# A change to a kernel

A Trainium2 kernel in Tile for eight cores. Each change is traced through the code before it is run; then its result is given, and at the end why.

## The inputs

From the reference program:

~~~python
kernel_name = 'mk_conv_preact_d2_conv_nchw192_1a3352'
~~~

The reference program's inputs, by name, type and shape, before any split over the cores:

~~~text
x: bfloat16 [32, 192, 56, 56]
L0_conv_W1: bfloat16 [256, 192]
L0_conv_b1: bfloat16 [256]
L0_conv_Wv: bfloat16 [256, 192]
L0_conv_bv: bfloat16 [256]
L0_conv_W2: bfloat16 [192, 256]
L0_conv_b2: bfloat16 [192]
L0_conv_alpha: bfloat16 [1]
L0_conv_beta: bfloat16 [1]
L1_conv_qkv_w: bfloat16 [576, 192]
L1_conv_qkv_b: bfloat16 [576]
L1_conv_proj_w: bfloat16 [192, 192]
L1_conv_proj_b: bfloat16 [192]
L1_conv_bias_table: bfloat16 [49, 6]
~~~

## The kernel

This version passes the check below. Parts that the changes do not touch are left out, as marked.

~~~python
import numpy as np
import concourse.bass as bass
import concourse.tile as tile
from concourse import mybir
from concourse.replica_groups import get_cc_xor_peer_info
F32 = mybir.dt.float32
BF = mybir.dt.bfloat16
AF = mybir.ActivationFunctionType
OP = mybir.AluOpType
AX = mybir.AxisListType
NI = 4
C = 192
HW = 56
PX = HW * HW
GROUPS = [list(range(8))]
def input_shard_spec():
    return {"x": (("core_a", "core_b", "hbm"), None, None, None)}
def yx(ap):
    return ap.rearrange("c (y x) -> c y x", x=HW)
class K:
    pass
def setup(k):
# ... lines 23 to 25 left out
    ident = cp.tile([128, 128], BF, name="ident")
# ... lines 27 to 29 left out
    G = cp.tile([96, 96], F32, name="G")
# ... lines 31 to 35 left out
    hm = cp.tile([128, 2, 4, 8, 4], BF, name="hm")
    nc.gpsimd.memset(hm[:], 0.0)
    hs = cp.tile([128, 2, 8], BF, name="hs")
    nc.gpsimd.memset(hs[:], 0.0)
    BO = cp.tile([128, 128], F32, name="BO")
# ... lines 41 to 48 left out
    ones = cp.tile([128, 32], BF, name="ones")
    nc.gpsimd.memset(ones[:], 1.0)
    k.ones = ones
    k.fill = k.wload.tile([128, 512], BF, name="fill")
    nc.vector.memset(k.fill[:], 0.0)
    k.ones128 = cp.tile([128, 1], BF, name="ones128")
    nc.gpsimd.memset(k.ones128[:], 1.0)
    left = cp.tile([112, 4], F32, name="left")
# ... lines 57 to 59 left out
    lr = cp.tile([112, 2], F32, name="lr")
    nc.vector.tensor_reduce(out=lr[:, 0:1], in_=left[:], axis=AX.X, op=OP.add)
    nc.vector.tensor_scalar(out=lr[:, 1:2], in0=lr[:, 0:1], scalar1=-1.0, scalar2=1.0, op0=OP.mult, op1=OP.add)
    PI = cp.tile([112, 7, 4], BF, name="PI")
# ... lines 64 to 68 left out
    k.PI = cp.tile([112, 7, 8, 4], BF, name="PIh")
    nc.gpsimd.tensor_copy(out=k.PI[:], in_=PI[:].unsqueeze(2).broadcast_to([112, 7, 8, 4]))
def setup_weights(k):
    nc, ins = k.nc, k.ins
    cp, ps, ident = k.const, k.ps0, k.ident
    def load_cast_col(name, dram_ap, shape):
        t = cp.tile(shape, BF, name=name + "_b")
        nc.sync.dma_start(out=t[:], in_=dram_ap)
        f = cp.tile(shape, F32, name=name)
        nc.vector.tensor_copy(out=f[:], in_=t[:])
        return f
    W1n = cp.tile([128, 2, 193], BF, name="W1n")
    nc.sync.dma_start(out=W1n[:, :, 0:192], in_=ins["L0_conv_W1"].rearrange("(t d) c -> d t c", t=2))
    with nc.allow_non_contiguous_dma(reason="bias columns"):
# ... lines 83 to 85 left out
        qb = cp.tile([128, 4], BF, name="qkb_b")
# ... lines 87 to 90 left out
        k.qkb = cp.tile([128, 4], F32, name="qkb")
        nc.vector.tensor_copy(out=k.qkb[:], in_=qb[:])
        k.pb = load_cast_col("pb", ins["L1_conv_proj_b"].rearrange("(t d) -> d t", t=2), [96, 2])
        ab = cp.tile([112, 2], BF, name="ab_b")
        nc.sync.dma_start(out=ab[:, 0:1], in_=ins["L0_conv_alpha"].unsqueeze(0).broadcast_to([112, 1]))
        nc.sync.dma_start(out=ab[:, 1:2], in_=ins["L0_conv_beta"].unsqueeze(0).broadcast_to([112, 1]))
        k.nab = cp.tile([112, 2], F32, name="nab")
# ... lines 98 to 100 left out
    def transposed(name, src, n_out, n_in, step, dst_p, dst_t, brow=None):
        nt = n_out // step
        nat = wl.tile([step, nt, n_in], BF, name=name + "_n")
        nc.sync.dma_start(out=nat[:], in_=src.rearrange("(t d) c -> d t c", t=nt))
        rows = dst_p + (1 if brow is not None else 0)
        T = cp.tile([rows, dst_t, n_out], BF, name=name)
        for ct in range(dst_t):
            for t0 in range(0, nt, 4):
                n = min(4, nt - t0)
                pt = ps.tile([dst_p, 4, step], BF, name="tp", tag="m")
# ... lines 111 to 113 left out
        if brow is not None:
            nc.sync.dma_start(out=T[dst_p:dst_p + 1, dst_t - 1, :], in_=brow.unsqueeze(0))
        return T
    k.W1T = transposed("W1T", ins["L0_conv_W1"], 256, 192, 128, 96, 2, ins["L0_conv_b1"])
    k.WvT = transposed("WvT", ins["L0_conv_Wv"], 256, 192, 128, 96, 2, ins["L0_conv_bv"])
    k.W2T = transposed("W2T", ins["L0_conv_W2"], 192, 256, 96, 128, 2)
    k.qkvT = transposed("qkvT", ins["L1_conv_qkv_w"], 576, 192, 96, 96, 2, ins["L1_conv_qkv_b"])
    k.wC = cp.tile([96, 2, 128], BF, name="wC")
    nc.vector.tensor_copy(out=k.wC[:, :, 0:64], in_=k.qkvT[0:96, :, 128:192])
    nc.vector.tensor_copy(out=k.wC[:, :, 64:128], in_=k.qkvT[0:96, :, 320:384])
    pn = wl.tile([96, 2, 192], BF, name="pw_n")
    nc.sync.dma_start(out=pn[:], in_=ins["L1_conv_proj_w"].rearrange("(t d) c -> d t c", t=2))
    k.pT = cp.tile([128, 2, 192], BF, name="pT")
    nc.vector.memset(k.pT[:], 0.0)
    for c, w in ((0, 128), (1, 64)):
        pt = ps.tile([128, 2, 96], BF, name="tp", tag="m")
# ... lines 130 to 132 left out
WIDE = 22
LV = 32
UROW = 14 * LV
CLS = [(4, 18), (1, 20), (1, 20), (0, 18)]
QX0 = [0, 11, 25, 38]
def setup_mask(k):
# ... lines 139 to 141 left out
    Te = k.Te = cp.tile([6, 49], F32, name="Te")
    nc.scalar.activation(out=Te[:], in_=Tn[:], func=AF.Exp)
    B = wl.tile([6, 7, 14, LV], BF, name="B")
    nc.gpsimd.memset(B[:], 0.0)
# ... lines 146 to 149 left out
    Z = wl.tile([6, UROW], BF, name="Z")
    nc.gpsimd.memset(Z[:], 0.0)
    n = 6 * 21 * UROW
    D = k.dram.tile([LV + n], BF, name="Dmask")
# ... lines 154 to 158 left out
    k.W = W = wl.tile([112, 14, 6, WIDE], BF, name="W")
# ... lines 160 to 164 left out
def split_mask(k):
    nc, cp, W = k.nc, k.const, k.W
    k.Mk = []
    for j in (0, 1, 3):
        e0, w = CLS[j]
        M = cp.tile([112, 6, 14, w], BF, name="Mk%d" % j)
        for h in range(6):
            if True:
                nc.gpsimd.tensor_copy(out=M[:, h], in_=W[:, :, h, e0:e0 + w])
        k.Mk.append(M)
    k.Mk = [k.Mk[0], k.Mk[1], k.Mk[1], k.Mk[2]]
def strip(s):
    return max(0, 8 * s - 3), min(HW, 8 * s + 5)
def krows(t):
    return max(0, 8 * t - 3), min(HW, 8 * t + 11)
def av_pieces(s):
    r0, r1 = strip(s)
    for t in (s - 1, s):
        if 0 <= t < 7:
            a, b = krows(t)
            a, b = max(a, r0), min(b, r1)
            for j in range(4):
                yield t, j, a, b
def setup_pad(k):
    nc = k.nc
    cp = k.const
    k.padr = {s: cp.tile([128, 2, strip(s)[1] - strip(s)[0], HW], BF, name="padr%d" % s) for s in (0, 7)}
    k.pade = cp.tile([128, 2, 2, 3], BF, name="pade")
    tot = cp.tile([128, 2], F32, name="padtot")
    ones = cp.tile([112, 32], BF, name="ones_late")
    nc.vector.memset(ones[:], 1.0)
    nc.vector.tensor_tensor(out=ones[0:96, 0:1], in0=k.mv, in1=k.mv, op=OP.is_equal)
    for ct in range(2):
        heads = [(32 * h, h) for h in range(4)] if ct == 0 else [(64, 4), (96, 5)]
# ... lines 199 to 203 left out
        for s in (3, 0, 7):
            r0, r1 = strip(s)
            den = k.psd.tile([128, r1 - r0, HW], F32, name="dpad", tag="d")
            for g, h in heads:
                first = True
                for t, j, a, b in av_pieces(s):
                    w = CLS[j][1]
                    q = QX0[j]
                    o = 8 * t - 3
                    nc.tensor.matmul(den[g:g + 32, a - r0:b - r0, q:q + w], lhsT=ones[:],
                                     rhs=k.Mk[j][:, h, a - o:b - o, :], start=first, stop=True, skip_group_check=True)
                    first = False
            if s == 3:
                nc.scalar.copy(out=tot[lo:, ct:ct + 1], in_=den[lo:, 4, 28:29])
            if s in (0, 7):
                nc.scalar.activation(out=k.padr[s][lo:, ct], in_=den[lo:], func=AF.Identity, scale=-1.0, bias=tot[lo:, ct:ct + 1])
            else:
                for e in range(2):
                    nc.scalar.activation(out=k.pade[lo:, ct, e, :], in_=den[lo:, 4, 53 * e:53 * e + 3], func=AF.Identity, scale=-1.0, bias=tot[lo:, ct:ct + 1])
def group_norm(k, x, xn, order):
    nc, sm = k.nc, k.small
    st = sm.tile([96, 2, 7, 6], F32, name="gst")
    mv = sm.tile([96, 2, 2], F32, name="gmv")
    for ct in range(2):
        for q in range(7):
            nc.vector.bn_stats(out=st[:, ct, q, :], in_=x[:, ct, 448 * q:448 * q + 448])
            yield
        nc.vector.bn_aggr(out=mv[:, ct, :], in_=st[:, ct])
        if ct == 0:
            k.mv = mv[:, 0, 0:1]
    me = sm.tile([96, 2, 2], F32, name="gme")
# ... lines 235 to 238 left out
    pg = k.b([96, 2, 2], F32, "pg")
    nc.tensor.matmul(pg[:].rearrange("p a b -> p (a b)"), lhsT=k.G[:], rhs=me[:].rearrange("p a b -> p (a b)"), start=True, stop=True)
    k.me = me[:, 0, 0:1]
    yield
    ge = sm.tile([96, 2, 2], F32, name="gge")
    nc.vector.tensor_copy(out=ge[:], in_=pg[:])
    va = sm.tile([96, 2], F32, name="gva")
# ... lines 246 to 249 left out
    rs = sm.tile([96, 2], F32, name="grs")
    nc.scalar.activation(out=rs[:], in_=va[:], func=AF.Ln)
    nc.scalar.activation(out=rs[:], in_=rs[:], func=AF.Exp, scale=-0.5)
    yield
    nb = sm.tile([96, 2], F32, name="gnb")
# ... lines 255 to 258 left out
    for ct in range(2):
        for dst, src in order(xn[0:96, ct, :], x[:, ct, :]):
            if k.starting and n % 2 == 0:
                nc.vector.tensor_scalar(out=dst, in0=src, scalar1=rs[:, ct:ct + 1], scalar2=nb[:, ct:ct + 1], op0=OP.mult, op1=OP.add)
            elif k.starting and n % 4 == 1:
                nc.scalar.activation(out=dst, in_=src, func=AF.Identity, scale=rs[:, ct:ct + 1], bias=nb[:, ct:ct + 1])
            else:
                nc.gpsimd.tensor_scalar(out=dst, in0=src, scalar1=rs[:, ct:ct + 1], scalar2=nb[:, ct:ct + 1], op0=OP.mult, op1=OP.add)
            n += 1
            yield
    k.st = st
def warm_up(k, after, n, cols=512):
    p, w = after.shape
    k.nc.vector.tensor_copy(out=k.fill[0:p, 0:w], in_=after)
    o = k.b([128, 512], F32, "warm")
    for _ in range(n):
        k.nc.tensor.matmul(o[:, 0:cols], lhsT=k.ident[:], rhs=k.fill[:, 0:cols], start=True, stop=True)
def region_order(xn, x):
    v = xn.rearrange("c (j r y x) -> c j r y x", r=4, y=4, x=28)
    for r in range(4):
        ry, rx = r // 2, r % 2
        yield v[:, :, r], yx(x)[:, 28 * ry:28 * ry + 28, 28 * rx:28 * rx + 28].rearrange("c (j y) x -> c j y x", y=4)
def block_order(xn, x):
    v = xn.rearrange("c (t j y x) -> c t j y x", j=4, y=8, x=14)
    for j in range(4):
        yield v[:, :, j], x.rearrange("c (t y x) -> c t y x", y=8, x=HW)[:, :, :, 14 * j:14 * j + 14]
def load(k, i):
    x = k.xp.tile([96, 2, PX], BF, name="x")
    src = k.ins["x"][i].rearrange("(t c) h w -> c t (h w)", t=2)
    for ct in range(2):
        k.nc.sync.dma_start(out=x[:, ct, :], in_=src[:, ct, :])
    return x
def split_hi_lo(k, src, hi, lo):
    k.nc.vector.tensor_copy(out=hi, in_=src)
    k.nc.vector.tensor_sub(out=lo, in0=src, in1=hi)
def together(*gens):
    gens = list(gens)
    while gens:
        for g in list(gens):
            if next(g, gens) is gens:
                gens.remove(g)
            else:
                yield
def layer0(k, i, x, xn):
    nc, sm = k.nc, k.small
    yield from group_norm(k, x, xn, region_order)
    def chunk(ct, r, j):
        p = 97 if ct else 96
        return xn[0:p, ct, 448 * j + 112 * r:448 * j + 112 * r + 112]
    k.phase = ""
    xT = k.xT
# ... lines 310 to 320 left out
    def gather_T(lhs, alloc):
        o = alloc([128, 193], F32, "gT")
        for r in range(4):
            for j in range(7):
                nc.tensor.matmul(o[32 * r:32 * r + 32, :], lhsT=lhs(j, r), rhs=xT[:, j, r, 0:193], start=(j == 0), stop=(j == 6))
        return o
    def back(src, dst, alloc):
        o = alloc([97, 2, 128], BF, "bk")
        nc.tensor.transpose(o[0:96, 0, :], src[:, 0:96], k.ident[:])
        nc.tensor.transpose(o[0:97, 1, :], src[:, 96:193], k.ident[:])
        yield
        nc.vector.tensor_copy(out=dst[0:96, 0, :], in_=o[0:96, 0, :])
        nc.vector.tensor_copy(out=dst[0:97, 1, :], in_=o[0:97, 1, :])
        yield
    C2 = sm.tile([97, 2, 4, 2, 32], BF, name="C2")
    poolf = sm.tile([128, 193], F32, name="poolf")
    rn = sm.tile([112, 7, 4, 8], F32, name="rn")
    def proj_d(W, rhs, n, name, alloc):
        o = alloc([128, 2, n], F32, name)
        for dt in range(2):
            for ct in range(2):
                w = 97 if ct else 96
                nc.tensor.matmul(o[:, dt, :], lhsT=W[0:w, ct, 128 * dt:128 * dt + 128], rhs=rhs[0:w, ct, :], start=(ct == 0), stop=(ct == 1))
        return o
    def norms():
        for j in range(7):
            sq = k.sqp.tile([128, 2, 448], BF, name="sq")
            for dt in range(2):
                o = k.b([128, 448], F32, "xq")
                if k.starting and dt == 0 and j < 3:
                    nc.tensor.matmul(o[:], lhsT=k.ident[:], rhs=k.fill[:, 0:448], start=True, stop=True)
                for ct in range(2):
                    nc.tensor.matmul(o[:], lhsT=k.W1T[0:96, ct, 128 * dt:128 * dt + 128], rhs=xn[0:96, ct, 448 * j:448 * j + 448], start=(ct == 0), stop=(ct == 1))
                yield
                nc.scalar.activation(out=sq[:, dt, :], in_=o[:], func=AF.Square, bias=k.b1[:, dt:dt + 1])
                yield
            ssq = k.b([112, 4, 8], F32, "ssq")
# ... lines 358 to 362 left out
    def centers():
        pp = gather_T(lambda j, r: k.PI[:, j].rearrange("p h m -> p (h m)"), k.c)
        yield
        nc.vector.tensor_scalar(out=poolf[:], in0=pp[:], scalar1=1.0 / 196, scalar2=None, op0=OP.mult)
        poolb = sm.tile([128, 193], BF, name="poolb", tag="tb")
        nc.vector.tensor_copy(out=poolb[:], in_=poolf[:])
        yield
        poolh = sm.tile([97, 2, 128], BF, name="poolh", tag="th")
        yield from back(poolb, poolh, k.c)
        pool = poolh[:].rearrange("p t (r h m) -> p t r h m", r=4, h=8)[:, :, :, 0, :]
        cq = proj_d(k.W1T, pool, 16, "cq", k.c)
        yield
        cqs = sm.tile([128, 2, 16], F32, name="cqs")
        nc.vector.tensor_copy(out=cqs[:], in_=cq[:])
        csq = sm.tile([128, 2, 16], F32, name="csq")
        nc.vector.tensor_mul(out=csq[:], in0=cqs[:], in1=cqs[:])
        yield
        cnp = k.c([128, 32], F32, "cnp")
        nc.tensor.matmul(cnp[:], lhsT=k.BO[:], rhs=csq[:].rearrange("p a b -> p (a b)"), start=True, stop=True)
        yield
        cr = sm.tile([128, 32], F32, name="cr")
        nc.vector.tensor_scalar(out=cr[:], in0=cnp[:], scalar1=1e-24, scalar2=None, op0=OP.max)
        yield
        nc.scalar.activation(out=cr[:], in_=cr[:], func=AF.Ln, scale=65536.0)
        nc.scalar.activation(out=cr[:], in_=cr[:], func=AF.Exp, scale=-0.5, bias=k.l256[:])
        yield
        cn = sm.tile([128, 2, 16], F32, name="cn")
        nc.vector.tensor_mul(out=cn[:].rearrange("p a b -> p (a b)"), in0=cqs[:].rearrange("p a b -> p (a b)"), in1=cr[:])
        cb = sm.tile([128, 2, 4, 8, 4], F32, name="cb")
# ... lines 392 to 395 left out
        ch = sm.tile([128, 2, 128], BF, name="ch", tag="c1")
        cl = sm.tile([128, 2, 128], BF, name="cl")
# ... lines 398 to 415 left out
    rn = rn[:].rearrange("p j r h -> p (j r h)")
    nc.scalar.activation(out=rn, in_=rn, func=AF.Ln, scale=65536.0)
    nc.scalar.activation(out=rn, in_=rn, func=AF.Exp, scale=-0.5, bias=k.l256[0:112])
    yield
    k.phase = ""
    sg = k.simp.tile([112, 224, 4], F32, name="sg")
    mx = sm.tile([112, 224], F32, name="mx")
    eqt = k.simp.tile([128, 896], BF, name="eqt", tag="e")
    mk = k.simp.tile([112, 224, 4], BF, name="mk")
    acc = sm.tile([112, 224], BF, name="acc")
    sim = k.simp.tile([112, 7, 4, 32], BF, name="sim")
    def assign(a, b):
        s = sg[:, a:b, :]
        sf = s.rearrange("p a m -> p (a m)")
        nc.scalar.activation(out=sf, in_=sf, func=AF.Exp, scale=k.nab[:, 0:1], bias=k.nab[:, 1:2])
        yield
        nc.vector.tensor_scalar(out=sf, in0=sf, scalar1=1e19, scalar2=1.0, op0=OP.min, op1=OP.add)
        yield
        nc.scalar.activation(out=sf, in_=sf, func=AF.Ln)
        nc.scalar.activation(out=sf, in_=sf, func=AF.Exp, scale=-1.0)
        yield
        nc.vector.tensor_reduce(out=mx[:, a:b], in_=s, axis=AX.X, op=OP.max)
# ... lines 438 to 451 left out
    for j0, j1 in ((0, 2), (2, 4), (4, 6), (6, 7)):
        S = k.b([112, j1 - j0, 4, 2, 32], F32, "S0")
# ... lines 454 to 474 left out
    yield
    pa = gather_T(lambda j, r: sim[:, j, r, :], k.b)
    yield
    agb = sm.tile([128, 193], BF, name="agb", tag="tb")
    nc.vector.tensor_add(out=agb[:], in0=pa[:], in1=poolf[:])
    yield
    ag = sm.tile([97, 2, 128], BF, name="ag", tag="th")
    yield from back(agb, ag, k.b)
    pn = k.b([128, 1], F32, "pn")
    for j in range(7):
        nc.tensor.matmul(pn[:], lhsT=mkv[:, j, :], rhs=k.ones[0:112, 0:1], start=(j == 0), stop=(j == 6))
    yield
    rc = sm.tile([128, 1], F32, name="rc")
# ... lines 488 to 492 left out
    avm = sm.tile([128, 2, 128], BF, name="avm", tag="c1")
# ... lines 494 to 504 left out
    simt = k.simp.tile([128, 896], BF, name="simt", tag="e")
# ... lines 506 to 516 left out
    for ct in range(2):
        for ry, j0, j1, rx in ((a, b, c, d) for a in range(2) for b, c in ((0, 4), (4, 7)) for d in range(2)):
# ... lines 519 to 523 left out
            o = k.b([96, n, 28], F32, "o0")
            nc.tensor.matmul(o[:].rearrange("p a b -> p (a b)"), lhsT=k.Zr[:, r, 96 * ct:96 * ct + 96], rhs=simT[:, j0:j1].rearrange("p a b -> p (a b)"), start=True, stop=not act)
            if act:
                nc.tensor.matmul(o[:], lhsT=k.ident[0:96, 0:96], rhs=xv, start=False, stop=True)
            yield
            if act:
                nc.scalar.activation(out=xv, in_=o[:], func=AF.Identity, bias=k.b2[:, ct:ct + 1])
            else:
                nc.vector.scalar_tensor_tensor(out=xv, in0=o[:], scalar=k.b2[:, ct:ct + 1], in1=xv, op0=OP.add, op1=OP.add)
            yield
def background(k):
    for i in range(NI):
        xn = k.xn[(2 * i) % 3]
        k.phase = "dve"
# ... lines 538 to 540 left out
        for _ in group_norm(k, k.xs[i], xn, block_order):
            if saves:
                ct, q = saves.pop(0)
                dst = k.X1[:, ct, 64 * i + 8 * q:64 * i + 8 * q + 8, :].rearrange("p y x -> p (y x)")
                k.nc.sync.dma_start(out=dst, in_=k.xs[i][:, ct, 448 * q:448 * q + 448])
# ... lines 546 to 549 left out
def on_act(k):
    k.turn += {"act": 0.1, "dve": 0.9, "dve2": 0.9, "mid": 0.5, "": 0.5}[k.phase]
    if k.turn >= 1:
        k.turn -= 1
        return True
    return False
def qkv_uses(k, i, qk=(), v=()):
    nc = k.nc
    xn = k.xn[(2 * i + 1) % 3]
    def use(w, t, evs, raster=False):
        box = []
        def mm():
            o = k.f([128, 448], F32, "qkp")
            box.append(o)
            for ct in range(2):
                rhs = xn[0:96, ct, 448 * t:448 * t + 448]
                d = o[:]
                if raster:
                    rhs = rhs.rearrange("c (j y x) -> c y j x", j=4, x=14)
                    d = d.rearrange("c (y j x) -> c y j x", j=4, x=14)
                nc.tensor.matmul(d, lhsT=w(ct), rhs=rhs, start=(ct == 0), stop=(ct == 1))
        def ev():
            for e in evs:
                e(box[0])
        return mm, ev
    def act_bias(dst, p, c, shape=None):
        def e(o):
            src = o[p] if shape is None else shape(o[p])
            if on_act(k):
                nc.scalar.activation(out=dst, in_=src, func=AF.Identity, bias=k.qkb[p, c:c + 1])
            else:
                nc.vector.tensor_scalar(out=dst, in0=src, scalar1=k.qkb[p, c:c + 1], scalar2=None, op0=OP.add)
        return e
    vec_bias = act_bias
    full, lo, hi = slice(0, 128), slice(0, 64), slice(64, 128)
    def spread(kt, kz, heads, c):
        def e(o):
            for h in heads:
                g = 32 * (h % 4)
                s = g + (64 if c else 0)
                nc.sync.dma_start(out=kz[g:g + 32, h, :], in_=kt[s:s + 32, c, :])
        return e
    def q_c(t):
        dst = k.qC[lo, 448 * t:448 * t + 448].rearrange("c (y j x) -> c y j x", j=4, x=14)
        return act_bias(dst, lo, 2, lambda o: o.rearrange("c (j y x) -> c y j x", j=4, x=14))
    for t in qk:
        kt = k.kp.tile([128, 2, 448], BF, name="kt")
        kz = k.kz[k.nkz % 3]
        k.nkz += 1
        k.kt[i, t] = kz
        yield use(lambda ct: k.qkvT[0:96, ct, 192:320], t, [vec_bias(kt[:, 0, :], full, 1), spread(kt, kz, range(4), 0)])
        yield use(lambda ct: k.wC[:, ct, :], t, [q_c(t), vec_bias(kt[hi, 1, :], hi, 2), spread(kt, kz, (4, 5), 1)])
        yield use(lambda ct: k.qkvT[0:96, ct, 0:128], t, [act_bias(k.qA[:, 448 * t:448 * t + 448], full, 0)], True)
    for t in v:
        V = k.Vp.tile([112, 4, 192], BF, name="V")
        k.V[i, t] = V
        for j0 in (0, 2):
            box = []
            def mm(j0=j0, box=box):
                o = k.f([112, 2, 192], F32, "vp")
                box.append(o)
                for jj in range(2):
                    j = j0 + jj
                    for ct in range(2):
                        w = 97 if ct else 96
                        kb = xn[0:w, ct, 448 * t + 112 * j:448 * t + 112 * j + 112]
                        nc.tensor.matmul(o[:, jj, :], lhsT=kb, rhs=k.qkvT[0:w, ct, 384:576], start=(ct == 0), stop=(ct == 1))
            def ev(j0=j0, box=box, V=V):
                if not on_act(k):
                    nc.vector.tensor_copy(out=V[:, j0:j0 + 2, :], in_=box[0][:])
                else:
                    nc.scalar.copy(out=V[:, j0:j0 + 2, :], in_=box[0][:])
            yield mm, ev
SCALE = 32 ** -0.5
def av_steps(k, i, s, fq):
    nc = k.nc
    r0, r1 = strip(s)
    R = r1 - r0
    n = R * HW
    x = k.xs[i]
    st = {}
    pieces = list(av_pieces(s))
    flat = lambda t: t.rearrange("p a b -> p (a b)")
    def pads(dst, ct):
        if s in (0, 7):
            nc.tensor.matmul(flat(dst[:]), lhsT=k.ident[:], rhs=flat(k.padr[s][:, ct]), start=True, stop=True, skip_group_check=True)
        else:
            for e in range(2):
                nc.tensor.matmul(dst[:, :, 53 * e:53 * e + 3], lhsT=k.ident[:], rhs=k.pade[:, ct, e, :].unsqueeze(1).broadcast_to([128, R, 3]), start=(e == 0), stop=True, skip_group_check=True)
    def piece(m, half):
        t, j, a, b = pieces[m]
        k.mask(i, t, j)
        w = CLS[j][1]
        q0 = QX0[j]
        base = krows(t)[0]
        P = k.P[i, t, j]
        V = k.V[i, t]
        heads = range(4) if half == 0 else (4, 5)
        for h in heads:
            g = 32 * (h if half == 0 else h - 4)
            rhs = P[:, h, (a - base) * w:(b - base) * w]
            nc.tensor.matmul(st["num"][g:g + 32, a - r0:b - r0, q0:q0 + w], lhsT=V[:, j, 32 * h:32 * h + 32], rhs=rhs,
                             start=(m == 0 and half == 0), stop=True, skip_group_check=True)
        for h in heads:
            g = 32 * (h if half == 0 else h - 2)
            rhs = P[:, h, (a - base) * w:(b - base) * w]
            nc.tensor.matmul(st["den"][g:g + 32, a - r0:b - r0, q0:q0 + w], lhsT=k.ones[0:112, :], rhs=rhs, start=False, stop=True, skip_group_check=True)
    def begin_a():
        st["den"] = k.nd([128, R, HW], "den")
        st["num"] = k.nd([128, R, HW], "num")
        st["at"] = k.at[k.nat % 2]
        k.nat += 1
        pads(st["den"], 0)
    def begin_b():
        st["den"] = st["num"] = k.nd([128, R, HW], "numden")
        pads(st["den"], 1)
    def rcp_a():
        rd = st["rd"] = k.rdp.tile([128, 448], F32, name="rd")
        nc.scalar.activation(out=rd[:, 0:n], in_=flat(st["den"][:]), func=AF.Ln)
        nc.scalar.activation(out=rd[:, 0:n], in_=rd[:, 0:n], func=AF.Exp, scale=-1.0, accum_out=k.es[:, 336 + 8 * i + s:337 + 8 * i + s])
    def rcp_b():
        rd = st["rd"] = k.rdp.tile([128, 448], F32, name="rd")
        nc.scalar.activation(out=rd[0:64, 0:n], in_=flat(st["den"][64:128]), func=AF.Ln)
        nc.scalar.activation(out=rd[0:64, 0:n], in_=rd[0:64, 0:n], func=AF.Exp, scale=-1.0, accum_out=k.es[0:64, 368 + 8 * i + s:369 + 8 * i + s])
    def mul(half):
        p = slice(0, 64 if half else 128)
        nc.vector.tensor_mul(out=st["at"][p, half, 0:n], in0=flat(st["num"][p]), in1=st["rd"][p, 0:n])
    def proj(co):
        box = []
        def mm():
            o = k.f([96, 448], F32, "pr")
            box.append(o)
            for ct in range(2):
                nc.tensor.matmul(o[:, 0:n], lhsT=k.pT[:, ct, 96 * co:96 * co + 96], rhs=st["at"][:, ct, 0:n], start=(ct == 0), stop=(ct == 1))
        def ev():
            xv = x[:, co, r0 * HW:r1 * HW]
            nc.vector.scalar_tensor_tensor(out=xv, in0=box[0][:, 0:n], scalar=k.pb[:, co:co + 1], in1=xv, op0=OP.add, op1=OP.add)
            if co == 1:
                k.strip_done(i, s)
        return mm, ev
    def finish():
        mul(1)
        fq.append(proj(0))
        fq.append(proj(1))
    def burst(half, m0):
        def e():
            if m0 == 0:
                (begin_b if half else begin_a)()
            for m in range(m0, min(m0 + 4, len(pieces))):
                piece(m, half)
        return e
    A = [burst(0, m) for m in range(0, len(pieces), 4)]
    B = [burst(1, m) for m in range(0, len(pieces), 4)]
    return [None] + A + [None, rcp_a, lambda: mul(0)] + B + [None, rcp_b, finish]
def attention(k):
    nc = k.nc
    slots = [(i, t, j, hp) for i in range(NI) for t in range(7) for j in range(4) for hp in range(3)]
    N = len(slots)
    fq, av = [], []
    pend = []
    later = []
    masked = set()
    S = {}
    k.P, k.V, k.kt = {}, {}, {}
    k.nat = 0
    def fstep():
        if pend:
            pend.pop()()
        if fq:
            mm, ev = fq.pop(0)
            mm()
            pend.append(ev)
    def fflush():
        while pend or fq:
            fstep()
    def emit_s(n):
# ... lines 726 to 729 left out
        if hp == 0:
            k.P[i, t, j] = k.Pp.tile([112, 6, 14 * w], BF, name="P", tag="P%d" % w)
        S[n] = k.ps_s.tile([112, 2, 512], F32, name="S")
        q = (k.qA if hp < 2 else k.qC)[:]
        for hh in range(2):
            kb = k.kt[i, t][:, 2 * hp + hh, 112 * j:112 * j + 112]
            qb = yx(q)[:, a:b, QX0[j]:QX0[j] + w]
            nc.tensor.matmul(S[n][:, hh, 0:m], lhsT=kb, rhs=qb, start=True, stop=True)
    def emit_exp(n):
        i, t, j, hp = slots[n]
        a, b = krows(t)
        m = (b - a) * CLS[j][1]
        nc.scalar.activation(out=k.P[i, t, j][:, 2 * hp:2 * hp + 2, 0:m], in_=S.pop(n)[:, :, 0:m], func=AF.Exp, scale=SCALE, accum_out=k.es[0:112, n:n + 1])
    def mask(i, t, j):
        if (i, t, j) in masked:
            return
        masked.add((i, t, j))
        a, b = krows(t)
        o = a - (8 * t - 3)
        P = k.P[i, t, j]
        m = (b - a) * CLS[j][1]
        mk = k.Mk[j][:, :, o:o + b - a, :].rearrange("p h b e -> p h (b e)")
        eng = nc.gpsimd if i < NI - 1 and j in (1, 2) and (j == 1 or t not in (0, 6)) else nc.vector
        eng.tensor_tensor(out=P[:, :, 0:m], in0=P[:, :, 0:m], in1=mk, op=OP.mult)
    k.mask = mask
    def strip_done(i, s):
        cuts = k.cuts(i)
        if s in cuts:
            c = cuts.index(s)
            r0 = strip(cuts[c - 1])[1] if c else 0
            later.append([8 if i < NI - 1 else 6 if s in (4, 5) else 2, lambda: send(k, i, r0, strip(s)[1], later)])
    k.strip_done = strip_done
    fq += qkv_uses(k, 0, (0, 1), (0,))
    fflush()
    hold = k.small.tile([96, 1], F32, name="ghold")
    nc.gpsimd.tensor_tensor(out=hold[:], in0=k.st[:, 1, 6, 0:1], in1=k.qA[0:96, 0:1], op=OP.mult)
    steps_done = 0
    emit_s(0)
    for n in range(N):
        i, t, j, hp = slots[n]
        pos = n % 12
        if pos == 0:
            av += av_steps(k, i, t - 1, fq) if t else (av_steps(k, i - 1, 6, fq) + av_steps(k, i - 1, 7, fq) if i else [])
            total = len(av)
            gone = 0
            if t < 6:
                fq += qkv_uses(k, i, (t + 2,) if t < 5 else (), (t + 1,))
            elif i + 1 < NI:
                while k.ready < i + 2:
                    next(k.bg)
                fq += qkv_uses(k, i + 1, (0, 1), (0,))
        if pos == 11:
            while len(fq) > 2 or (pend and fq):
                fstep()
        if n + 1 < N:
            if pos == 11 and (slots[n + 1][0], slots[n + 1][1]) not in k.kt:
                fflush()
            emit_s(n + 1)
        emit_exp(n)
        if hp == 1 and n > 2:
            pi, pt, pj, _ = slots[n - 2]
            mask(pi, pt, pj)
        fstep()
        want = total * (pos + 1) // 12
        while gone < want:
            one = av.pop(0)
            gone += 1
            if one:
                one()
        if len(fq) > 10 - pos:
            fstep()
        goal = NB * ((n + 1) / 66 if n < 66 else 1 + (n - 65) / 84)
        while steps_done < goal:
            steps_done += 1
            if next(k.bg, "end") == "end":
                steps_done = 1e9
        run_later(later, 1)
    for s in (6, 7):
        for one in av_steps(k, NI - 1, s, fq):
            if one:
                one()
        fflush()
    while later:
        run_later(later, 1)
NB = 188
LEAD = 50
def run_later(later, n):
    for one in list(later):
        one[0] -= n
        if one[0] <= 0:
            later.remove(one)
            one[1]()
def pieces_of_image(k, i):
    r0 = 0
    for s in k.cuts(i):
        yield i, r0, strip(s)[1]
        r0 = strip(s)[1]
def send(k, i, r0, r1, later):
    nc = k.nc
    every, sem = k.every[i, r0]
    if i == NI - 1 and r0 >= strip(4)[0]:
        if r0 >= strip(6)[0]:
            k.final.append((i, r0, r1))
        else:
            send_to_first(k, [(i, r0, r1)])
            later.append([4, lambda: store_pieces(k, [(i, r0, r1)])])
        return
    inc = k.cc.remote_dma_broadcast_einops(every[:], k.xs[i][:, :, r0 * HW:r1 * HW], remote_sem=sem, repeat="R p t f -> S R t p f")
    k.cc.wait_inc(sem, inc, acquire=[every[:]])
    def store():
        out = k.out.rearrange("(r i) c h w -> i r c (h w)", i=NI)[i]
        nc.sync.dma_start(out=out[:, :, r0 * HW:r1 * HW], in_=every[:].rearrange("r t p f -> r (t p) f"), cond=k.first)
    later.append([10 if i < NI - 1 else 3, store])
    if r1 == HW and i + 3 < NI:
        later.append([24, lambda: k.xs.append(load(k, i + 3))])
def send_to_first(k, pcs):
    nc, cc = k.nc, k.cc
    for arm in k.tc.SwitchCoreId([mybir.EngineType.Pool], n=128):
# ... lines 848 to 850 left out
        for i, r0, r1 in pcs:
            every, sem = k.every[i, r0]
            for ct in range(2):
                cc.remote_dma(every[rank, ct], k.xs[i][:, ct, r0 * HW:r1 * HW], remote_sem=sem, pid=to.peer_pid,
                              routing_id=to.peer_routing_id, dma_engine_mask=to.peer_dma_mask)
        if rank == 0:
# ... lines 857 to 860 left out
def store_pieces(k, pcs):
    nc = k.nc
    for i, r0, r1 in pcs:
        every, sem = k.every[i, r0]
        out = k.out.rearrange("(r i) c h w -> i r c (h w)", i=NI)[i]
        nc.sync.dma_start(out=out[:, :, r0 * HW:r1 * HW], in_=every[:].rearrange("r t p f -> r (t p) f"), cond=k.first)
LIMIT = 2.0 ** 50
def check_range(k):
# ... lines 869 to 875 left out
    n = k.small.tile([128, 1], F32, name="okn")
    nc.vector.tensor_reduce(out=n[:], in_=k.oks[:], axis=AX.X, op=OP.add)
    nb = k.small.tile([128, 2], BF, name="okb")
    nc.vector.tensor_copy(out=nb[:, 0:1], in_=n[:])
    nc.vector.tensor_copy(out=nb[:, 1:2], in_=n[:])
    o = k.f([1, 2], F32, "okp")
    nc.tensor.matmul(o[:], lhsT=k.ones128[:], rhs=nb[:], start=True, stop=True)
    c = k.small.tile([1, 1], mybir.dt.int32, name="okc")
    nc.vector.tensor_copy(out=c[:], in_=o[0:1, 0:1])
    return nc.values_load(c[0:1, 0:1], min_val=0, max_val=1024)
def raster_order(xn, x):
    yield xn, x
def guarded(k):
    from contextlib import ExitStack
    nc, tc, ins = k.nc, k.tc, k.ins
    PS = bass.MemoryType.PSUM
    with ExitStack() as es:
        pool = lambda name, bufs, **kw: es.enter_context(tc.tile_pool(name=name, bufs=bufs, **kw))
        cp = pool("g_const", 1)
        tmp = tc.tile_pool(name="g_tmp", bufs=1)
        tp = tmp.__enter__()
        pp = pool("g_ps", 1, space=PS)
        k.b = lambda shape, dt, name: pp.tile(shape, dt, name=name, tag="gn")
        WW = 62
        XP = k.dram.tile([97, 2, 64 * NI + 8, WW], BF, name="g_xp")
        Y = k.dram.tile([96, 2, 64 * NI, HW], BF, name="g_y")
        T = tp.tile([6, 49], BF, name="g_T")
        nc.sync.dma_start(out=T[:], in_=ins["L1_conv_bias_table"].rearrange("i h -> h i"))
        B = tp.tile([6, 21, 14, LV], BF, name="g_B")
# ... lines 905 to 910 left out
        D = k.dram.tile([LV + n], BF, name="g_D")
        nc.sync.dma_start(out=D[0:LV].unsqueeze(0), in_=B[0:1, 0, 0, :])
        nc.sync.dma_start(out=D[LV:LV + n].rearrange("(u h f) -> h u f", h=6, u=21), in_=B[:].rearrange("h u c v -> h u (c v)"))
        M = cp.tile([112, 14, 6, 20], BF, name="g_M")
# ... lines 915 to 918 left out
        z = tp.tile([97, 34 * WW], BF, name="g_z")
        nc.vector.memset(z[:], 0.0)
        rows = 64 * NI + 8
        for ct in range(2):
            for r in range(0, rows, 33):
                m = min(33, rows - r)
                nc.sync.dma_start(out=XP[:, ct, r:r + m, :].rearrange("p y x -> p (y x)"), in_=z[:, 0:m * WW])
        for i in range(NI):
            for ct in range(2):
                nc.sync.dma_start(out=k.X1[:, ct, 64 * i + HW:64 * i + 64, :].rearrange("p y x -> p (y x)"), in_=z[0:96, 0:8 * HW])
        tmp.__exit__(None, None, None)
        fp = pool("g_work", 1)
        x = k.xp.tile([96, 2, PX], BF, name="x")
        xn = k.xn[0]
        for i in range(NI):
            nc.sync.dma_start(out=x[:], in_=k.X1[:, :, 64 * i:64 * i + HW, :].rearrange("p t y x -> p t (y x)"))
            for _ in group_norm(k, x, xn, raster_order):
                pass
            for ct in range(2):
                w = 97 if ct else 96
                nc.sync.dma_start(out=XP[0:w, ct, 64 * i + 3:64 * i + 3 + HW, 3:3 + HW], in_=yx(xn[0:w, ct, :]))
        with tc.For_i(0, 8 * 8 * NI, 8) as r:
            for j in range(4):
                xw = fp.tile([97, 2, 14, 20], BF, name="g_xw")
                x1 = fp.tile([96, 2, 8, 14], BF, name="g_x1")
                xq = fp.tile([97, 2, 8, 14], BF, name="g_xq")
# ... lines 945 to 949 left out
                q = fp.tile([96, 2, 112], BF, name="g_q")
                kk = fp.tile([96, 2, 280], BF, name="g_k")
                for dst, src, c0, m in ((q, xq, 0, 112), (kk, xw, 192, 280)):
                    o = pp.tile([96, 2, 512], F32, name="g_qk", tag="qk")
# ... lines 954 to 958 left out
                V = fp.tile([100, 3, 192], BF, name="g_V")
                for c in range(3):
                    n = 100 if c < 2 else 80
                    o = pp.tile([100, 192], F32, name="g_v", tag="gn")
# ... lines 963 to 966 left out
                at = fp.tile([128, 2, 112], BF, name="g_at")
                nc.vector.memset(at[64:128, 1], 0.0)
                for h in range(6):
                    g, p = h // 3, 32 * (h % 3)
                    S = pp.tile([112, 14, 20], F32, name="g_S", tag="S")
                    nc.tensor.matmul(S[:].rearrange("p a b -> p (a b)"), lhsT=q[p:p + 32, g, :], rhs=kk[p:p + 32, g, :], start=True, stop=True)
                    l = fp.tile([112, 14, 20], F32, name="g_l")
                    nc.vector.scalar_tensor_tensor(out=l[:], in0=S[:], scalar=SCALE, in1=M[:, :, h, :], op0=OP.mult, op1=OP.add)
                    lf = l[:].rearrange("p a b -> p (a b)")
                    mx = fp.tile([112, 1], F32, name="g_mx")
# ... lines 977 to 979 left out
                    e = fp.tile([112, 280], F32, name="g_e")
                    den = fp.tile([112, 1], F32, name="g_den")
                    nc.scalar.activation(out=e[:], in_=lf, func=AF.Exp, accum_out=den[:])
                    nc.vector.reciprocal(out=den[:], in_=den[:])
                    P = fp.tile([112, 280], BF, name="g_P")
                    nc.vector.tensor_scalar(out=P[:], in0=e[:], scalar1=den[:, 0:1], scalar2=None, op0=OP.mult)
                    pt = pp.tile([100, 3, 112], BF, name="g_pt", tag="pt")
                    PT = fp.tile([100, 3, 112], BF, name="g_PT")
# ... lines 988 to 992 left out
                    O = pp.tile([32, 112], F32, name="g_O", tag="O")
                    for c in range(3):
                        n = 100 if c < 2 else 80
                        nc.tensor.matmul(O[:], lhsT=V[0:n, c, 32 * h:32 * h + 32], rhs=PT[0:n, c, :], start=(c == 0), stop=(c == 2))
                    nc.scalar.copy(out=at[p:p + 32, g, :], in_=O[:])
                y = fp.tile([96, 2, 8, 14], BF, name="g_yb")
                for co in range(2):
                    o = pp.tile([96, 8, 14], F32, name="g_pr", tag="gn")
                    for ct in range(2):
                        nc.tensor.matmul(o[:].rearrange("p a b -> p (a b)"), lhsT=k.pT[:, ct, 96 * co:96 * co + 96], rhs=at[:, ct, :], start=(ct == 0), stop=(ct == 1))
                    nc.vector.scalar_tensor_tensor(out=y[:, co], in0=o[:], scalar=k.pb[:, co:co + 1], in1=x1[:, co], op0=OP.add, op1=OP.add)
                    nc.sync.dma_start(out=Y[:, co, bass.ds(r, 8), 14 * j:14 * j + 14], in_=y[:, co])
        ev = [k.dram.tile([8, 2, 96, PX], BF, name="g_ev%d" % i) for i in range(NI)]
        with tc.collective(replica_groups=GROUPS, shared_outs=[t[:] for t in ev], sems=NI) as cc:
            for i in range(NI):
                inc = cc.remote_dma_broadcast_einops(ev[i][:], Y[:, :, 64 * i:64 * i + HW, :].rearrange("p t y x -> p t (y x)"), remote_sem=cc.sems[i], repeat="R p t f -> S R t p f")
                cc.wait_inc(cc.sems[i], inc, acquire=[ev[i][:]])
        out = k.out.rearrange("(r i) c h w -> i r c (h w)", i=NI)
        for i in range(NI):
            nc.sync.dma_start(out=out[i], in_=ev[i][:].rearrange("r t p f -> r (t p) f"), cond=k.first)
def kernel(tc: tile.TileContext, ins: dict, outs: list) -> None:
    from contextlib import ExitStack
    k = K()
    k.tc, k.nc, k.ins, k.out = tc, tc.nc, {n: v[tuple(slice(None) for _ in v.shape)] for n, v in ins.items()}, outs[0]
    nc = k.nc
    PS = bass.MemoryType.PSUM
    k.cuts = lambda i: [1, 2, 3, 4, 5, 7] if i < NI - 1 else [1, 2, 3, 4, 5, 6, 7]
    k.first = nc.sync.partition_id() == 0
    with ExitStack() as es:
        es.enter_context(nc.allow_low_precision(reason="bf16 operands, float32 sums"))
        es.enter_context(nc.allow_non_contiguous_dma(reason="image rows"))
        pool = lambda name, bufs, **kw: es.enter_context(tc.tile_pool(name=name, bufs=bufs, **kw))
        nc.scalar.preload_act_table_set("natural_log_exp_and_others")
        k.dram = pool("dram", 1, space=bass.MemoryType.DRAM)
        k.const = pool("const", 1)
        k.X1 = k.dram.tile([96, 2, 64 * NI, HW], BF, name="X1")
        k.xp = pool("xp", 3)
        k.small = pool("small", 1)
        k.starting = True
        k.turn, k.phase = 0.0, ""
        work = pool("work", 1)
        k.simp = pool("simp", 1)
        k.sqp = pool("sqp", 2)
        with tc.tile_pool(name="ps0", bufs=6, space=PS) as ps0, tc.tile_pool(name="psd", bufs=2, space=PS) as psd, tc.tile_pool(name="wload", bufs=1) as wl:
            k.ps0, k.psd, k.wload = ps0, psd, wl
            k.b = k.f = lambda shape, dt, name: ps0.tile(shape, dt, name=name, tag="m")
            k.c = lambda shape, dt, name: psd.tile(shape, dt, name=name, tag="d")
            k.xn = [work.tile([97, 2, PX], BF, name="xn%d" % v) for v in range(3)]
            k.Tn = wl.tile([6, 49], BF, name="Tn")
            nc.sync.dma_start(out=k.Tn[:], in_=k.ins["L1_conv_bias_table"].rearrange("i h -> h i"))
            k.xs = [load(k, 0)]
# ... lines 1044 to 1051 left out
            row = wl.tile([1, 448], BF, name="row")
# ... lines 1053 to 1057 left out
            k.l256 = k.const.tile([128, 1], F32, name="l256")
            nc.vector.memset(k.l256[:], float(np.log(256.0)))
            k.xT = work.tile([112, 7, 4, 194], BF, name="xT")
            nc.gpsimd.memset(k.xT[:, :, :, 192:194], 1.0)
            k.Zr = work.tile([128, 4, 192], BF, name="Zr")
# ... lines 1063 to 1070 left out
                next(k.bg)
            warm_up(k, k.me, 8)
            while k.ready < 1:
                next(k.bg)
            k.ok = work.tile([128, 1], F32, name="ok")
            k.oks = work.tile([128, 8], F32, name="oks")
            k.es = work.tile([128, 402], BF, name="es")
            nc.vector.memset(k.es[:], 0.0)
            k.at = [work.tile([128, 2, 448], BF, name="at%d" % v) for v in range(2)]
            for v in range(2):
                nc.gpsimd.memset(k.at[v][:, 1, :], 0.0)
            k.qA = work.tile([128, PX], BF, name="qA")
            k.qC = work.tile([128, PX], BF, name="qC")
            nc.vector.memset(k.qC[64:128, :], 0.0)
            k.kz = [work.tile([128, 6, 448], BF, name="kz%d" % v) for v in range(3)]
            k.nkz = 0
            for v in range(3):
                nc.gpsimd.memset(k.kz[v][:], 0.0)
        k.starting = False
        inner = es.enter_context(ExitStack())
        pool = lambda name, bufs, **kw: inner.enter_context(tc.tile_pool(name=name, bufs=bufs, **kw))
        k.Pp = pool("Pp", 6)
        k.kp = pool("kp", 1)
        k.Vp = pool("Vp", 4)
        k.rdp = pool("rdp", 1)
        k.ps_s = pool("ps_s", 2, space=PS)
        k.ps_m = pool("ps_m", 4, space=PS)
        k.nd = lambda shape, name: k.ps_m.tile(shape, F32, name=name, tag="m")
        k.b = k.c = k.f = lambda shape, dt, name: k.ps_m.tile(shape, dt, name=name, tag="m")
        pcs = [p for i in range(NI) for p in pieces_of_image(k, i)]
        k.every = {}
        for i, r0, r1 in pcs:
            k.every[i, r0] = k.dram.tile([8, 2, 96, (r1 - r0) * HW], BF, name="every%d_%d" % (i, r0))
        with tc.collective(replica_groups=GROUPS, shared_outs=[t[:] for t in k.every.values()] + [k.oks[:]], sems=len(pcs) + 1) as k.cc:
            for key, sem in zip(k.every, k.cc.sems):
                k.every[key] = (k.every[key], sem)
            k.final = []
            attention(k)
            send_to_first(k, k.final)
            store_pieces(k, k.final)
            safe = check_range(k)
        inner.close()
        with tc.If(safe < 1024):
            guarded(k)
~~~

## The check

Each version is built for the chip and then run in the instruction-level simulator with its race detector on. The run must end, and the outputs must be finite and agree with the reference within bounds. A version can fail by a data race, a semaphore race, a deadlock, NaN or inf, wrong values, a read of memory that it has not written, or a refusal by the build. The simulator fills memory that was never written with NaN and refuses most reads of bytes that still belong to an earlier tile. Tile gives a tile its slot at its first write; tiles of one tag take their slots in the order in which the code first writes them, while other ready work may be reordered; a deadlock over slots is found when the kernel is built.

## Change 1, to the kernel above

~~~diff
--- before.py
+++ after.py
@@ -664,16 +664,16 @@
         st["den"] = st["num"] = k.nd([128, R, HW], "numden")
         pads(st["den"], 1)
     def rcp_a():
-        rd = st["rd"] = k.rdp.tile([128, 448], F32, name="rd")
+        rd = st["rd", 0] = k.rd()
         nc.scalar.activation(out=rd[:, 0:n], in_=flat(st["den"][:]), func=AF.Ln)
         nc.scalar.activation(out=rd[:, 0:n], in_=rd[:, 0:n], func=AF.Exp, scale=-1.0, accum_out=k.es[:, 336 + 8 * i + s:337 + 8 * i + s])
     def rcp_b():
-        rd = st["rd"] = k.rdp.tile([128, 448], F32, name="rd")
+        rd = st["rd", 1] = k.rd()
         nc.scalar.activation(out=rd[0:64, 0:n], in_=flat(st["den"][64:128]), func=AF.Ln)
         nc.scalar.activation(out=rd[0:64, 0:n], in_=rd[0:64, 0:n], func=AF.Exp, scale=-1.0, accum_out=k.es[0:64, 368 + 8 * i + s:369 + 8 * i + s])
     def mul(half):
         p = slice(0, 64 if half else 128)
-        nc.vector.tensor_mul(out=st["at"][p, half, 0:n], in0=flat(st["num"][p]), in1=st["rd"][p, 0:n])
+        nc.vector.tensor_mul(out=st["at"][p, half, 0:n], in0=flat(st["num"][p]), in1=st["rd", half][p, 0:n])
     def proj(co):
         box = []
         def mm():
@@ -804,11 +804,30 @@
             if next(k.bg, "end") == "end":
                 steps_done = 1e9
         run_later(later, 1)
-    for s in (6, 7):
-        for one in av_steps(k, NI - 1, s, fq):
-            if one:
-                one()
-        fflush()
+    wide = [k.kz[v][:].rearrange("p h n -> p (h n)").bitcast(F32)[:, 448 * u:448 * u + 448] for v in range(2) for u in range(2)]
+    k.rd = lambda: wide.pop(0)
+    nd = k.nd
+    six, seven = ([one for one in av_steps(k, NI - 1, s, fq) if one] for s in (6, 7))
+    banks = []
+    def short(shape, name):
+        if name != "num":
+            banks.append(k.ps_s.tile([128, 2, 512], F32, name="S"))
+        return banks[-1][:, 1 if name == "num" else 0, 0:shape[1] * HW].rearrange("p (a b) -> p a b", b=HW)
+    def split(steps):
+        h = (len(steps) - 4) // 2
+        return steps[:h], steps[h], steps[h + 1], steps[h + 2:-2], steps[-2], steps[-1]
+    a6, rcp_a6, mul6, b6, rcp_b6, fin6 = split(six)
+    a7, rcp_a7, mul7, b7, rcp_b7, fin7 = split(seven)
+    for one in a6:
+        one()
+    fflush()
+    for one in b6 + [rcp_a6, rcp_b6]:
+        one()
+    k.nd = short
+    for one in a7 + b7 + [rcp_a7, rcp_b7, mul6, fin6, mul7, fin7]:
+        one()
+    k.nd = nd
+    fflush()
     while later:
         run_later(later, 1)
 NB = 188
@@ -1016,7 +1035,7 @@
     k.tc, k.nc, k.ins, k.out = tc, tc.nc, {n: v[tuple(slice(None) for _ in v.shape)] for n, v in ins.items()}, outs[0]
     nc = k.nc
     PS = bass.MemoryType.PSUM
-    k.cuts = lambda i: [1, 2, 3, 4, 5, 7] if i < NI - 1 else [1, 2, 3, 4, 5, 6, 7]
+    k.cuts = lambda i: [1, 2, 3, 4, 5, 7] if i < NI - 1 else [1, 2, 3, 4, 5, 7]
     k.first = nc.sync.partition_id() == 0
     with ExitStack() as es:
         es.enter_context(nc.allow_low_precision(reason="bf16 operands, float32 sums"))
@@ -1092,7 +1111,8 @@
         k.Pp = pool("Pp", 6)
         k.kp = pool("kp", 1)
         k.Vp = pool("Vp", 4)
-        k.rdp = pool("rdp", 1)
+        rdp = pool("rdp", 1)
+        k.rd = lambda: rdp.tile([128, 448], F32, name="rd")
         k.ps_s = pool("ps_s", 2, space=PS)
         k.ps_m = pool("ps_m", 4, space=PS)
         k.nd = lambda shape, name: k.ps_m.tile(shape, F32, name=name, tag="m")
~~~

### Trace

1. The diff, in order.
   - `rcp_a`, `rcp_b`: the reciprocal buffer comes from `k.rd()` and is kept under `st["rd", 0]` and `st["rd", 1]`.
   - `mul(half)`: reads `st["rd", half]`. Its numerator operand is still `flat(st["num"][p])`.
   - Tail of `attention`: `wide` makes four F32 views over `k.kz[0]` and `k.kz[1]`. The steps of strips 6 and 7 are split and reordered. `short` takes strip 7's sums from `k.ps_s` instead of `k.ps_m`.
   - `k.cuts` for the last image loses 6, so one `every` buffer and one semaphore fewer.
   - `k.rdp` becomes a local `rdp` behind `k.rd`.

2. Reciprocal names. `rcp_a` writes `("rd", 0)` and `mul(0)` reads it; `rcp_b` writes `("rd", 1)` and `mul(1)` inside `finish` reads it. Inside the main loop the order is still A, rcp_a, mul(0), B, rcp_b, finish, on the one-slot `rd` tag. Each `rd` is read by its `mul` before the next `k.rd()`, so no slot is held over.

3. The views. `kz` is [128, 6, 448] BF, so 2688 elements, 1344 as F32. The slices are 0:448 and 448:896, both inside. Two tiles times two slices give four buffers. Calls after the switch: rcp_a6, rcp_b6, rcp_a7, rcp_b7, exactly four pops. Start bytes 0 and 1792 are multiples of 4.

4. Are `kz[0]` and `kz[1]` still needed? There are 28 `kt` assignments, the last (3,6) with number 27, so `kz[0]`; (3,4) is number 25, `kz[1]`. Their last readers are the score matmuls in `emit_s`, issued in the loop before the tail. The new writes are ScalarE writes to the same tiles, and tracked tile accesses order them after those reads.

5. The split. `av_steps` returns `[None] + A + [None, rcp_a, mul0] + B + [None, rcp_b, finish]`. Without the Nones the length is 2h+4. Strip 6 has pieces of t=5 and t=6, 8 in all, so h=2 and length 8: `steps[:2]` is A, `steps[2]` rcp_a, `steps[3]` mul0, `steps[4:6]` B, then rcp_b and finish. Strip 7 has only t=6, 4 pieces, h=1, length 6. The indices match.

6. PSUM space. `short` asks for [128, 2, 512] F32, 4 KiB per partition, as the existing `S` tiles do, in two slots. Strip 7 (rows 53 to 56, R=3, n=168) calls it for "den", "num" and "numden": two `S` tiles, with num in the second bank of the first. Each view is 168 columns in one bank, so den and num have separate zero regions. The last two score tiles have been read by `emit_exp` before, so both slots can come free. Strip 6 uses `ps_m`: den, num, then numden, at most three of four.

7. Does rcp_a6 still read the A denominator? The tail runs `a6`, `fflush()`, then `for one in b6 + [rcp_a6, rcp_b6]`. The first burst of b6 has `m0 == 0` and calls `begin_b`, which executes `st["den"] = st["num"] = k.nd([128, R, HW], "numden")`. `st` is one dict per strip, and `rcp_a` looks it up when called: `in_=flat(st["den"][:])`. In the old order rcp_a and mul(0) ran before `begin_b`. Now `st["den"]` is already the numden tile when rcp_a6 runs. Only the reciprocal received a key per half; den and num did not.

8. What lies in numden? `piece(m, 1)` with heads 4, 5 writes num at `g = 32 * (h - 4)`, partitions 0 to 63, and den at `g = 32 * (h - 2)`, partitions 64 to 127. So rcp_a6 takes Ln over all 128 partitions and 448 columns, where partitions 0 to 63 hold weighted sums of V for heads 4 and 5. V is a linear projection of normalised data, so these sums have both signs. `pads(dst, 1)` adds the pade correction; its writes to partitions below `lo` are in left-out lines, but it is a denominator term and cannot make every numerator positive.

9. Consequence. Ln of a negative argument is NaN, and Exp of it stays NaN in `rd[0:64, 0:448]`. The `accum_out` into `k.es[:, 336 + 8 * 3 + 6 : ...]`, column 366, sums NaN along those partitions. Then mul6, `mul(0)`, reads `st["num"]`, numden again, times that `rd`, and writes NaN to `at[0:64, 0]`. The contraction of `proj` runs over all partitions, so every output channel of such a pixel gets NaN, added into `x` rows 45 to 52. Strip 7 repeats this: `a7 + b7 + [rcp_a7, ...]` has begin_b7 before rcp_a7 and mul7.

10. Do den6 and num6 have any reader left? None: the sums of heads 0 to 3 are computed and dropped, so even the positive entries would give wrong values. Slots are merely released early; no cycle results.

11. Could the guard repair it? `check_range` feeds `tc.If(safe < 1024)` and `guarded` rewrites the output. Its comparison lines are left out, so whether a NaN in `k.es` lowers the count is not visible. NaN would in any case have been made on the way, in `rd`, `at`, `x` and the sent pieces.

12. The `at` buffers. `begin_a` alternates `k.nat % 2`, so strips 6 and 7 hold different ones while their four projections wait in `fq`. The final `fflush()` runs them with `k.nd` restored; `k.f` was never changed. These steps are sound.

13. Cuts. The last image now has 5 followed by 7: r0 = `strip(5)[1]` = 45, r1 = 56, both in `pieces_of_image` and in `strip_done`. `send` tests `r0 >= strip(6)[0]`, 45 >= 45, so the piece goes to `k.final`. `k.every[3, 45]` is 11·56 columns wide, which matches. Strip 6 is no cut and sends nothing. Consistent.

14. Weighing. Pool space, slots, the kz views and the cuts close. The rebinding of `st["den"]` and `st["num"]` by `begin_b` before `rcp_a` and `mul(0)` is fixed in program order, so it occurs on every schedule. Its first effect is Ln of signed numerators, so NaN is the forecast; wrong finite values come behind it. A pass would need the guard to overwrite everything with the NaN on the way tolerated.

Verdict before the run: it produces NaN or inf (chance of passing: 5 in 100).

### Result

The version produced NaN or inf.

~~~text
concourse.bass_interp.WorkerFailure: Worker process crashed during simulation: 1 (exit code 1), 3 (exit code 1), 4 (exit code 1), 5 (exit code 1), 6 (exit code 1), 8 (exit code 1)
Worker 1 raised bass_rust.NonfiniteError: dt.float32@numden_9169_set:[[448, 128], [1, 448]]_acted has 12789 nan elements, 22.30224609375%
(The other workers' errors are in this exception's `raised`, and on stderr.)
~~~

## Trying a fix

Steps 7 to 9 found it. The input named in the message, numden with 128 partitions of 448 columns, is strip 6's, read by ScalarE in rcp_a6; 12789 of 57344 elements give the 22.3 percent. Both den and num need a key per half, in strips 6 and 7.

~~~diff
--- before.py
+++ after.py
@@ -649,30 +649,30 @@
             g = 32 * (h if half == 0 else h - 4)
             rhs = P[:, h, (a - base) * w:(b - base) * w]
-            nc.tensor.matmul(st["num"][g:g + 32, a - r0:b - r0, q0:q0 + w], lhsT=V[:, j, 32 * h:32 * h + 32], rhs=rhs,
+            nc.tensor.matmul(st["num", half][g:g + 32, a - r0:b - r0, q0:q0 + w], lhsT=V[:, j, 32 * h:32 * h + 32], rhs=rhs,
                              start=(m == 0 and half == 0), stop=True, skip_group_check=True)
         for h in heads:
             g = 32 * (h if half == 0 else h - 2)
             rhs = P[:, h, (a - base) * w:(b - base) * w]
-            nc.tensor.matmul(st["den"][g:g + 32, a - r0:b - r0, q0:q0 + w], lhsT=k.ones[0:112, :], rhs=rhs, start=False, stop=True, skip_group_check=True)
+            nc.tensor.matmul(st["den", half][g:g + 32, a - r0:b - r0, q0:q0 + w], lhsT=k.ones[0:112, :], rhs=rhs, start=False, stop=True, skip_group_check=True)
     def begin_a():
-        st["den"] = k.nd([128, R, HW], "den")
-        st["num"] = k.nd([128, R, HW], "num")
+        st["den", 0] = k.nd([128, R, HW], "den")
+        st["num", 0] = k.nd([128, R, HW], "num")
         st["at"] = k.at[k.nat % 2]
         k.nat += 1
-        pads(st["den"], 0)
+        pads(st["den", 0], 0)
     def begin_b():
-        st["den"] = st["num"] = k.nd([128, R, HW], "numden")
-        pads(st["den"], 1)
+        st["den", 1] = st["num", 1] = k.nd([128, R, HW], "numden")
+        pads(st["den", 1], 1)
     def rcp_a():
         rd = st["rd", 0] = k.rd()
-        nc.scalar.activation(out=rd[:, 0:n], in_=flat(st["den"][:]), func=AF.Ln)
+        nc.scalar.activation(out=rd[:, 0:n], in_=flat(st["den", 0][:]), func=AF.Ln)
         nc.scalar.activation(out=rd[:, 0:n], in_=rd[:, 0:n], func=AF.Exp, scale=-1.0, accum_out=k.es[:, 336 + 8 * i + s:337 + 8 * i + s])
     def rcp_b():
         rd = st["rd", 1] = k.rd()
-        nc.scalar.activation(out=rd[0:64, 0:n], in_=flat(st["den"][64:128]), func=AF.Ln)
+        nc.scalar.activation(out=rd[0:64, 0:n], in_=flat(st["den", 1][64:128]), func=AF.Ln)
         nc.scalar.activation(out=rd[0:64, 0:n], in_=rd[0:64, 0:n], func=AF.Exp, scale=-1.0, accum_out=k.es[0:64, 368 + 8 * i + s:369 + 8 * i + s])
     def mul(half):
         p = slice(0, 64 if half else 128)
-        nc.vector.tensor_mul(out=st["at"][p, half, 0:n], in0=flat(st["num"][p]), in1=st["rd", half][p, 0:n])
+        nc.vector.tensor_mul(out=st["at"][p, half, 0:n], in0=flat(st["num", half][p]), in1=st["rd", half][p, 0:n])
     def proj(co):
         box = []
~~~

Each half now reads its own sums after begin_b has run. The first half's tiles live longer: strip 6 holds three of four ps_m slots with no projection between, and strip 7 holds both ps_s slots, asking for no third. The four wide buffers stay distinct and the projections follow the last mul. The main loop keeps its order. A second fault in the left-out receive lines or the merged last piece is the remaining risk, and it looks small. Chance of passing: 87 in 100.

The patched version passed the check.

The run confirms that each half reading its own den and num removes the NaN; the patched version was not run on a chip. The patch cures the fault and adds no explicit wait. It keeps strip 6's A tiles longer, as the new order requires. The forecast's "with no projection between" is false: `fflush()` after `a6` still issues strip 5's `proj(1)` from the same tag before `b6`. Calling `rcp_a6` and `mul6` before `b6` would also mend strip 6, at the cost of the new order.

## Why change 1 failed

The deciding rule is in the code: a closure that looks up a dict key when it is called gets the latest binding. Before the change, `rcp_a` and `mul(0)` ran before the first burst of B in every strip, so one key for both halves was enough.

On a chip the main path would be harmed too: `mul(0)` would multiply numden by the wrong reciprocal, and the sums of heads 0 to 3 would be dropped. Whether `guarded` would then overwrite the output depends on left-out lines of `check_range`.

The trace in hindsight. The forecast was right. Step 7 decided it, by asking what `st["den"]` names when `rcp_a6` runs; step 8 supplied the signed values. The counts of steps 4 and 13 hold: 28 `kt` assignments with (3,6) on `kz[0]`, and piece rows 45 to 56. Step 8 rested partly on left-out lines for what `pade` holds below `lo`, and step 11 left the guard open. The first result fits negative sums met by Ln; it does not settle the guard. The patched version keeps the `wide` views, `short` and the new cuts, so steps 3 to 6, 12 and 13 are borne out in the simulator.

To carry over. When a change reorders closures that share a dict, check for each key that every late lookup still comes before the next rebinding. If one of the shared names gets a key per half, check whether the others need it too.
